# Rescheduling the edge histogram, the two edge permutations and the root-term handling around the two relational convolution layers

A Trainium2 kernel in raw Bass, reviewed for correctness before it was run.

## The reference

~~~python
import numpy as np
import jax
import jax.numpy as jnp
def _softmax(x, axis=-1):
    return jax.nn.softmax(x, axis=axis)
def _gelu(x):
    return jax.nn.gelu(x, approximate=True)
def _silu(x):
    return jax.nn.silu(x)
def _sigmoid(x):
    return jax.nn.sigmoid(x)
def _layernorm(x, axis=-1, eps=1e-05):
    m = jnp.mean(x, axis=axis, keepdims=True)
    v = jnp.var(x, axis=axis, keepdims=True)
    return (x - m) / jnp.sqrt(v + eps)
def _scatter_add(tgt, idx, src, axis=0):
    return tgt.at[idx].add(src)
def _segment_sum(src, seg, n):
    return jax.ops.segment_sum(src, seg, n)
kernel_name = 'mk_gnn_preln_d2_gnn_r32_faad4d'
def setup_inputs(seed: int=0):
    np.random.seed(seed)
    _w = jnp.asarray
    def _rec_inputs():
        import jax
        import jax.numpy as jnp
        _gk = jax.random.key(seed)
        x = -0.0003713 + 1 * jax.random.normal(jax.random.fold_in(_gk, 1), (3125, 256), jnp.float32)
        src = jax.random.randint(jax.random.fold_in(_gk, 2), (50000,), 0, 3125, jnp.int32)
        dst = jnp.minimum((3125 * jax.random.uniform(jax.random.fold_in(_gk, 3), (50000,)) ** 2.0).astype(jnp.int32), 99999)
        _o = jnp.argsort(dst, stable=True)
        src = src[_o]
        dst = dst[_o]
        edge_type_8 = jax.random.randint(jax.random.fold_in(_gk, 12), (50000,), 0, 8, jnp.int32)
        return (x, src, dst, edge_type_8)
    x, src, dst, edge_type_8 = _rec_inputs()
    def _L0_gnn_setup():
        import jax, jax.numpy as jnp
        import numpy as np
        NUM_NODES = 50000
        NUM_EDGES = 25000
        NUM_REL = 8
        DIM = 256
        def _rgcn_conv(x, W, Wroot, b, src, dst, etype):
            N = x.shape[0]
            R = W.shape[0]
            xs = x[src]
            seg = dst * R + etype
            sums = jax.ops.segment_sum(xs, seg, num_segments=N * R)
            cnt = jax.ops.segment_sum(jnp.ones_like(xs[:, 0]), seg, num_segments=N * R)
            mean = sums / jnp.maximum(cnt, 1.0)[:, None]
            mean = mean.reshape(N, R, -1)
            return x @ Wroot + b + jnp.einsum('nrd,rde->ne', mean, W)
        key = jax.random.key(seed)
        ks = jax.random.split(key, 8)
        x = jax.random.normal(ks[0], (NUM_NODES, DIM), dtype=jnp.float32)
        edge_index = jax.random.randint(ks[1], (2, NUM_EDGES), 0, NUM_NODES, dtype=jnp.int64)
        edge_type = jax.random.randint(ks[2], (NUM_EDGES,), 0, NUM_REL, dtype=jnp.int64)
        s = 1.0 / np.sqrt(DIM)
        W1 = jax.random.normal(ks[3], (NUM_REL, DIM, DIM), dtype=jnp.float32) * s
        Wroot1 = jax.random.normal(ks[4], (DIM, DIM), dtype=jnp.float32) * s
        b1 = jnp.zeros((DIM,), dtype=jnp.float32)
        W2 = jax.random.normal(ks[5], (NUM_REL, DIM, DIM), dtype=jnp.float32) * s
        Wroot2 = jax.random.normal(ks[6], (DIM, DIM), dtype=jnp.float32) * s
        b2 = jnp.zeros((DIM,), dtype=jnp.float32)
        return {'x': x, 'edge_index': edge_index, 'edge_type': edge_type, 'W1': W1, 'Wroot1': Wroot1, 'b1': b1, 'W2': W2, 'Wroot2': Wroot2, 'b2': b2}
    _L0_gnn_all = _L0_gnn_setup()
    _L0_gnn_in = {k: v for k, v in _L0_gnn_all.items() if k in ('W1', 'Wroot1', 'b1', 'W2', 'Wroot2', 'b2')}
    del _L0_gnn_all
    def _L1_gnn_setup():
        import jax, jax.numpy as jnp
        import numpy as np
        N_NODES = 50000
        N_EDGES = 50000
        IN_DIM, OUT_DIM, N_HEADS = (256, 64, 4)
        EPS = 1e-12
        key = jax.random.key(seed)
        k1, k2, k3, k4, k5 = jax.random.split(key, 5)
        h = jax.random.normal(k1, (N_NODES, IN_DIM), dtype=jnp.float32)
        edge_index = jax.random.randint(k2, (2, N_EDGES), 0, N_NODES, dtype=jnp.int32)
        W = jax.random.normal(k3, (IN_DIM, OUT_DIM), dtype=jnp.float32) * 0.05
        Wl = jax.random.normal(k4, (N_HEADS, OUT_DIM), dtype=jnp.float32) * 0.05
        Wr = jax.random.normal(k5, (N_HEADS, OUT_DIM), dtype=jnp.float32) * 0.05
        b = jnp.zeros((OUT_DIM,), dtype=jnp.float32)
        return {'h': h, 'W': W, 'Wl': Wl, 'Wr': Wr, 'b': b, 'edge_index': edge_index}
    _L1_gnn_all = _L1_gnn_setup()
    _L1_gnn_in = {k: v for k, v in _L1_gnn_all.items() if k in ('W', 'Wl', 'Wr', 'b')}
    del _L1_gnn_all
    return {'x': x, 'src': src, 'dst': dst, 'edge_type_8': edge_type_8, 'L0_gnn_W1': _L0_gnn_in['W1'], 'L0_gnn_Wroot1': _L0_gnn_in['Wroot1'], 'L0_gnn_b1': _L0_gnn_in['b1'], 'L0_gnn_W2': _L0_gnn_in['W2'], 'L0_gnn_Wroot2': _L0_gnn_in['Wroot2'], 'L0_gnn_b2': _L0_gnn_in['b2'], 'L1_gnn_W': _L1_gnn_in['W'], 'L1_gnn_Wl': _L1_gnn_in['Wl'], 'L1_gnn_Wr': _L1_gnn_in['Wr'], 'L1_gnn_b': _L1_gnn_in['b']}
def reference(x, src, dst, edge_type_8, L0_gnn_W1, L0_gnn_Wroot1, L0_gnn_b1, L0_gnn_W2, L0_gnn_Wroot2, L0_gnn_b2, L1_gnn_W, L1_gnn_Wl, L1_gnn_Wr, L1_gnn_b):
    import jax
    import jax.numpy as jnp
    def _L0_gnn_ref(x, edge_index, edge_type, W1, Wroot1, b1, W2, Wroot2, b2):
        import jax, jax.numpy as jnp
        import numpy as np
        NUM_NODES = 50000
        NUM_EDGES = 25000
        NUM_REL = 8
        DIM = 256
        def _rgcn_conv(x, W, Wroot, b, src, dst, etype):
            N = x.shape[0]
            R = W.shape[0]
            xs = x[src]
            seg = dst * R + etype
            sums = jax.ops.segment_sum(xs, seg, num_segments=N * R)
            cnt = jax.ops.segment_sum(jnp.ones_like(xs[:, 0]), seg, num_segments=N * R)
            mean = sums / jnp.maximum(cnt, 1.0)[:, None]
            mean = mean.reshape(N, R, -1)
            return x @ Wroot + b + jnp.einsum('nrd,rde->ne', mean, W)
        src, dst = (edge_index[0], edge_index[1])
        h = _rgcn_conv(x, W1, Wroot1, b1, src, dst, edge_type)
        h = jax.nn.relu(h)
        h = _rgcn_conv(h, W2, Wroot2, b2, src, dst, edge_type)
        return h
    def _L1_gnn_ref(h, W, Wl, Wr, b, edge_index):
        import jax, jax.numpy as jnp
        import numpy as np
        N_NODES = 50000
        N_EDGES = 50000
        IN_DIM, OUT_DIM, N_HEADS = (256, 64, 4)
        EPS = 1e-12
        N = h.shape[0]
        H = Wl.shape[0]
        x = h @ W
        el = x @ Wl.T
        er = x @ Wr.T
        src, dst = (edge_index[0], edge_index[1])
        e = el[src] + er[dst]
        e = jnp.exp(jax.nn.leaky_relu(e, negative_slope=0.2))
        rowsum = jax.ops.segment_sum(e, src, num_segments=N)
        w = e / jnp.maximum(rowsum, EPS)[src]
        heads = [jax.ops.segment_sum(w[:, hd:hd + 1] * x[dst], src, num_segments=N) for hd in range(H)]
        out = jnp.stack(heads, axis=1)
        out = jax.nn.elu(out + b)
        return out.reshape(N, H * x.shape[1])
    edge_index = jnp.stack([src, dst])
    h = jnp.maximum(_layernorm(x, axis=-1), 0.0)
    x = x + _L0_gnn_ref(h, edge_index, edge_type_8, L0_gnn_W1, L0_gnn_Wroot1, L0_gnn_b1, L0_gnn_W2, L0_gnn_Wroot2, L0_gnn_b2)
    h = jnp.maximum(_layernorm(x, axis=-1), 0.0)
    x = x + _L1_gnn_ref(h, L1_gnn_W, L1_gnn_Wl, L1_gnn_Wr, L1_gnn_b, edge_index)
    return x
_drawn_inputs = setup_inputs
def setup_inputs(seed=0):
    import zlib
    import numpy as np
    out = dict(_drawn_inputs(seed))
    spreads = {'L0_gnn_b1': (0.0, 0.1), 'L0_gnn_b2': (0.0, 0.1), 'L1_gnn_b': (0.0, 0.1)}
    factors = {'L1_gnn_Wl': 8.0, 'L1_gnn_Wr': 8.0}
    for name, (base, spread) in spreads.items():
        noise = np.random.default_rng([zlib.crc32(name.encode()), seed]).standard_normal(out[name].shape)
        drawn = base * np.exp(spread * noise) if base else spread * noise
        out[name] = jnp.asarray(drawn.astype(out[name].dtype))
    for name, factor in factors.items():
        out[name] = (out[name] * factor).astype(out[name].dtype)
    return out
~~~

## The kernel before

This version passed the check below.

Parts that the change does not touch are left out, as marked.

~~~python
from contextlib import ExitStack
import numpy as np
import concourse.bass as bass
from concourse import mybir
F32 = mybir.dt.float32
F16 = mybir.dt.float16
I32 = mybir.dt.int32
U8 = mybir.dt.uint8
ALU = mybir.AluOpType
ACT = mybir.ActivationFunctionType
PE = mybir.EngineType.PE
DVE = mybir.EngineType.DVE
P = 128
SHIFT = 7
def build_gnn(nc, x, src, dst, etype, W1, Wroot1, b1, W2, Wroot2, b2, Wg, Wl, Wr, bg, out):
    N, D = x.shape
    E = src.shape[0]
    R = W1.shape[0]
    OD, HEADS = Wg.shape[1], Wl.shape[0]
    TILES = -(-N // P)
    TAIL = N - (TILES - 1) * P
    KH = D // P
    EP = next(p for p in range(P, 0, -1) if E % p == 0)
    EC = E // EP
    CHUNKS = -(-(E // P + TILES) // 16) * 16
    GROUPS = CHUNKS // 4
    TURNS = GROUPS // 4
    PLAIN_TURNS = 3
    HIST_IN_TURNS = (TILES // 5 - PLAIN_TURNS) * 40
    assert TILES % 5 == 0 and GROUPS % 8 == 0 and EC % 16 == 0
    assert CHUNKS >= EC and CHUNKS >= E // P + TILES and CHUNKS <= 512
    assert KH == 2 and HEADS * OD == D
    YC = R * D // 512
    HC = TILES * R
    TW = OD + HEADS
    AW = D + HEADS
    EPS_LN, EPS_ROW, SLOPE = 1e-5, 1e-12, 0.2
    y_dram = nc.dram_tensor("y_rows", (TILES * P * R, D), F32, kind="Internal").ap()
    tab_dram = nc.dram_tensor("attention_rows", (TILES * P, TW), F32, kind="Internal").ap()
    y_tiles = y_dram.rearrange("(t p r) d -> p t (r d)", p=P, r=R)
    tab_tiles = tab_dram.rearrange("(t p) c -> p t c", p=P)
    with ExitStack() as ctx:
        def sb(name, shape, dt):
            return ctx.enter_context(nc.sbuf_tensor(name, shape, dt))
        def sem(name):
            return ctx.enter_context(nc.semaphore(name))
        bank = [ctx.enter_context(nc.psum_tensor(f"bank{i}", [P, 512], F32)) for i in range(6)]
        turn16 = [ctx.enter_context(nc.psum_tensor(f"turn16_{i}", [P, 1024], F16)) for i in range(2)]
        root_ps, turn_ps, count_ps, hist_ps = bank[2:6]
        perm_ps = [t[:, :].bitcast(F32) for t in turn16]
        iota16 = sb("iota16", [P, 512], F16)
        iota4 = sb("iota4", [P, P, 4], F16)
        lane_no = sb("lane_no", [P, 1], F32)
        ident = sb("ident", [P, P], F32)
# ... lines 55 to 61 left out
        biasg = sb("biasg", [P, OD], F32)
        xb = sb("xb", [P, TILES * D], F32)
        acc = sb("acc", [P, TILES * AW], F32)
        feed = sb("feed", [P, 5, D], F32)
        hT = sb("hT", [P, 5, D], F32)
# ... lines 67 to 76 left out
        el_tab = sb("el_tab", [P, TILES * HEADS], F32)
        src_i = sb("src_i", [EP, EC], I32)
        dst_i = sb("dst_i", [EP, EC], I32)
        et_i = sb("et_i", [EP, EC], I32)
        lists = sb("lists", [EP, 9, CHUNKS], F32)
        tmp_i, tmp2_i, low_i = (lists[:, k, :].bitcast(I32) for k in range(3))
# ... lines 83 to 160 left out
        def at_least(eng, s, value):
            if not (isinstance(value, int) and value <= 0):
                eng.wait_ge(s, value)
        def turns(eng, step, lag, count=GROUPS, ring=4, peel=0):
            first = peel or (2 if lag >= 2 else 1)
            for i in range(first):
# ... lines 167 to 171 left out
            for q in range(lag):
                step(count // ring, q)
        def item(i, q, lag, count=GROUPS, ring=4):
            i2, q2 = i + (q - lag) // ring, (q - lag) % ring
            there = not isinstance(i, int) or 0 <= ring * i2 + q2 < count
            return there, ring * i2 + q2, i2, q2
        def tile_ids(engine, o, g):
# ... lines 179 to 181 left out
            return ids
        def node_tile(t, width=D):
            return bass.ds(t * width, width)
        block = ctx.enter_context(nc.Block())
        @block.sync
        def _(sp):
            sp.dma_start(dst_i[:, :], dst.rearrange("(p c) -> p c", p=EP)).then_inc(e_in, 16)
            sp.dma_start(src_i[:, :], src.rearrange("(p c) -> p c", p=EP)).then_inc(e_in, 16)
            sp.dma_start(et_i[:, :], etype.rearrange("(p c) -> p c", p=EP)).then_inc(e_in, 16)
            sp.wait_ge(const_done, 1)
            sp.dma_start(xb[:, 0:(TILES - 1) * D].rearrange("p (t d) -> p t d", d=D),
                         x[0:(TILES - 1) * P, :].rearrange("(t p) d -> p t d", p=P)).then_inc(x_in, 16)
            sp.dma_start(xb[0:TAIL, (TILES - 1) * D:], x[(TILES - 1) * P:, :]).then_inc(x_in, 16)
            def load_weights(W, Wroot, done):
                for k in range(KH):
# ... lines 197 to 204 left out
            with nc.allow_non_contiguous_dma(reason="two 64 x 4 matrices, turned"):
                sp.dma_start(head_w[:, OD:OD + HEADS], Wr.rearrange("h o -> o h")).then_inc(wg_in, 16)
                sp.dma_start(head_w[:, OD + HEADS:], Wl.rearrange("h o -> o h")).then_inc(wg_in, 16)
            def store_y(layer):
                with sp.Fori(0, TILES) as t:
                    for n in range(YC):
                        sp.wait_ge(y_out, (t + layer * TILES) * YC + n + 1)
                        sp.dma_start(y_tiles[:, bass.ds(t, 1), n * 512:(n + 1) * 512],
                                     ystage[:, n:n + 1, :]).then_inc(y_stored[n], 16)
            store_y(0)
            sp.wait_ge(root_prod, TILES)
            load_weights(W2, Wroot2, w2_in)
            sp.wait_ge(added1, CHUNKS)
            store_y(1)
            for n in range(5):
# ... lines 220 to 222 left out
            for t in range(0, TILES, 5):
# ... lines 224 to 226 left out
                sp.dma_start(out[t * P:(t + full) * P, :].rearrange("(t p) d -> p t d", p=P),
                             xb[:, t * D:(t + full) * D].rearrange("p (t d) -> p t d", d=D)).then_inc(out_stored, 16)
                if last:
                    sp.dma_start(out[(TILES - 1) * P:, :], xb[0:TAIL, (TILES - 1) * D:]).then_inc(out_stored, 16)
            sp.wait_ge(out_stored, 16 * (-(-TILES // 5) + 1))
        @block.gpsimd
        def _(pool):
# ... lines 234 to 239 left out
            def feed_tiles(phase):
                def step(i, q):
# ... lines 242 to 244 left out
                    at_least(pool, turned, t - 4 + phase * TILES)
                    pool.tensor_copy(feed[:, q, :], acc[:, node_tile(t)]).then_inc(fed, 1)
                turns(pool, step, 0, TILES, 5)
            def gather(layer, o, table, ring, used):
                def place(q, g):
                    pool.tensor_copy(idx_ring[:, 4 * q:4 * q + 4], o.idx[:, bass.ds(4 * g, 4)]).then_inc(idx_placed, 1)
                def step(i, q):
                    g = 8 * i + q
                    at_least(pool, used, g - 3)
                    pool.wait_ge(idx_placed, g + 1 + layer * (GROUPS + 1))
                    pool.sem_inc(pool_passed, 1)
                    for u in range(4):
# ... lines 257 to 269 left out
            gather(0, by_dst, y_dram, rows, summed1)
            pool.wait_ge(added1, CHUNKS)
            feed_tiles(1)
            for n in range(YC):
# ... lines 274 to 279 left out
            for n in range(5):
                pool.wait_ge(plus_done, n + 1)
                xs = xb[:, 5 * n * D:5 * (n + 1) * D]
                pool.tensor_tensor(xs, xs, expo[:, (n % 2) * 5 * D:(n % 2 + 1) * 5 * D], ALU.add).then_inc(out_done, 1)
        @block.tensor
        def _(pe):
            def turn_tile(i, q, phase):
                there, t, _, tq = item(i, q, 0, TILES, 5)
                if there:
# ... lines 289 to 292 left out
                    last.then_inc(turned, 1)
            def product_tile(i, q, layer):
                there, t, _, tq = item(i, q, 1, TILES, 5)
                if there:
                    pe.wait_ge(hT_done, t + 1 + layer * TILES)
                    for n in range(YC):
                        at_least(pe, y_out, (t + layer * TILES) * YC + n - 1)
                        for k in range(KH):
                            last = pe.matmul(bank[n % 2][:, :], hT[:, tq, k * P:(k + 1) * P],
                                             w_sb[:, k, n * 512:(n + 1) * 512], start=(k == 0), stop=(k == KH - 1))
                        last.then_inc(y_prod, 1)
                    at_least(pe, root_out, t + layer * TILES)
                    for k in range(KH):
                        last = pe.matmul(root_ps[:, 0:D], hT[:, tq, k * P:(k + 1) * P], wroot_sb[:, k, :],
                                         start=(k == 0), stop=(k == KH - 1))
                    last.then_inc(root_prod, 1)
            def histogram(c4, b):
                pe.wait_ge(hist_ready, c4 + 1)
                for u in range(4):
                    last = pe.matmul(hist_ps[:, 0:HC], lanes[:, b, :, u], wide[:, 4 * b + u, 0:HC],
                                     start=False, stop=False, skip_group_check=True)
                last.then_inc(hist_used, 1)
            def permute(c4, b):
                pe.wait_ge(perm_ready, c4 + 1)
                pe.wait_ge(perm_hi, c4 + 1)
                for u in range(4):
                    pe.matmul(perm_ps[0][:, 0:CHUNKS], lanes_hi[:, b, :, u], wide[:, 4 * b + u, :],
                              start=False, stop=False, skip_group_check=True)
                    last = pe.matmul(perm_ps[1][:, 0:CHUNKS], lanes_lo[:, b, :, u], wide[:, 4 * b + u, :],
                                     start=False, stop=False, skip_group_check=True)
                last.then_inc(perm_used, 1)
            def open_sum(ps, width):
                pe.matmul(ps[:, 0:width], zeros16[:, 0:P], zeros16[:, 0:width], start=True, stop=False,
                          skip_group_check=True)
            def sum_counts(n):
                pe.wait_ge(counts_ready, n + 1)
                at_least(pe, counts_read, n)
                pe.matmul(count_ps[:, 0:TILES], ones[0:EP, :], n_in[:, :], start=True, stop=True)
                pe.matmul(count_ps[:, TILES:2 * TILES], before[0:EP, :], n_in[:, :],
                          start=True, stop=True).then_inc(counts_summed, 1)
            pe.wait_ge(const_done, 1)
            sum_counts(0)
            pe.wait_ge(w1_in, 16 * (KH + 1))
            def layer1(i, q):
                turn_tile(i, q, 0)
                product_tile(i, q, 0)
            for q in range(5):
                layer1(0, q)
            sum_counts(1)
            with pe.Fori(1, PLAIN_TURNS) as i:
                for q in range(5):
                    layer1(i, q)
            open_sum(hist_ps, HC)
            with pe.Fori(PLAIN_TURNS, TILES // 5) as i:
                for q in range(5):
                    layer1(i, q)
                    for k in range(8):
                        histogram((i - PLAIN_TURNS) * 40 + q * 8 + k, (q * 8 + k) % 4)
            layer1(TILES // 5, 0)
            with pe.Fori(HIST_IN_TURNS // 4, EC // 16) as i:
                for b in range(4):
                    histogram(4 * i + b, b)
            open_sum(perm_ps[0], CHUNKS)
            open_sum(perm_ps[1], CHUNKS)
            with pe.Fori(0, GROUPS // 4) as i:
                for b in range(4):
                    permute(4 * i + b, b)
            pe.wait_ge(rcnt_done, 1)
            pe.wait_ge(order_done, 1)
            def turn_hot(g, gq, ready, read_out, done):
                pe.wait_ge(ready, g + 1)
                at_least(pe, read_out, g - 1)
                for u in range(4):
                    last = pe.transpose(turn16[gq % 2][:, u * P:(u + 1) * P], hot16[:, 4 * gq + u, :], ident16[:, :])
                last.then_inc(done, 1)
            def look_up(g, gq, ids, table, width, ready, used, done):
                pe.wait_ge(ready, g + 1)
                at_least(pe, used, g - 1)
                for u in range(4):
                    last = pe.matmul(bank[4 + gq % 2][:, u * width:(u + 1) * width],
                                     hotT[:, gq % 2, u * P:(u + 1) * P], table[:, node_tile(ids[u], width)],
                                     start=True, stop=True)
                last.then_inc(done, 1)
            def sum_rows(g, gi, gq, layer, ready, added, done):
                pe.wait_ge(ready, g + 1)
                at_least(pe, added, 4 * (g - 1))
                for u in range(4):
                    s = 4 * gq + u
                    pe.wait_ge(landed[s], 16 * (gi + 1 + layer * TURNS))
                    last = pe.matmul(bank[2 * (gq % 2) + u // 2][:, (u % 2) * D:(u % 2 + 1) * D],
                                     hot[:, s, :], rows[:, s, :], start=True, stop=True)
                last.then_inc(done, 1)
            def step1(i, q):
                there, g, _, gq = item(i, q, 0)
                if there:
                    turn_hot(g, gq, hot_ready, hotT_done, turnT)
                there, g, _, gq = item(i, q, 1)
                if there:
                    look_up(g, gq, tile_ids(PE, by_dst, g), rcnt, R, hotT_done, picked, looked)
                there, g, gi, gq = item(i, q, 3)
                if there:
                    sum_rows(g, gi, gq, 0, hot_w, added1, summed1)
            turns(pe, step1, 3)
            pe.wait_ge(w2_in, 16 * (KH + 1))
            def layer2(i, q):
                turn_tile(i, q, 1)
                product_tile(i, q, 1)
            turns(pe, layer2, 1, TILES, 5)
            open_sum(perm_ps[0], CHUNKS)
            open_sum(perm_ps[1], CHUNKS)
            def step2(i, q):
                there, g, gi, gq = item(i, q, 1)
                if there:
                    sum_rows(g, gi, gq, 1, hot2, added2, summed2)
                    permute(g + GROUPS, gq)
            turns(pe, step2, 1)
            pe.wait_ge(wg_in, 48)
            def table_rows(i, q):
                turn_tile(i, q, 2)
                there, t, _, tq = item(i, q, 1, TILES, 5)
                if there:
                    pe.wait_ge(hT_done, t + 1 + 2 * TILES)
                    at_least(pe, x1_out, t)
                    for k in range(KH):
                        last = pe.matmul(bank[0][0:OD, 0:P], wg_sb[:, k, :], hT[:, tq, k * P:(k + 1) * P],
                                         start=(k == 0), stop=(k == KH - 1))
                    last.then_inc(x1_prod, 1)
                there, t, _, tq = item(i, q, 2, TILES, 5)
                if there:
                    pe.wait_ge(x1_out, t + 1)
                    at_least(pe, tab_out, t)
                    pe.matmul(bank[1][:, 0:TW + HEADS], x1T[:, tq, :], head_w[:, :],
                              start=True, stop=True).then_inc(tab_prod, 1)
            turns(pe, table_rows, 2, TILES, 5)
            pe.wait_ge(tab_out, TILES)
            pe.wait_ge(order_done, 2)
            def step3(i, q):
# ... lines 430 to 439 left out
                if there:
                    look_up(g, gq, tile_ids(PE, by_src, g), el_tab, HEADS, hotT3, z_done, looked3)
                there, g, _, gq = item(i, q, 0)
                if there:
                    turn_hot(g, gq, hot3, hotT3, turnT3)
            turns(pe, step3, 4)
        @block.scalar
        def _(act):
            def square_roots(n):
                act.wait_ge(stats_done, n + 1)
                act.activation(rstd[:, :], mv[:, :, 1], ACT.Sqrt, bias=eps_col[:, 0:1]).then_inc(sqrt_done, 1)
            def turned_out(i, q, phase):
                there, t, _, tq = item(i, q, 0, TILES, 5)
                if there:
                    act.wait_ge(turned, t + 1 + phase * TILES)
                    if phase < 2:
                        at_least(act, root_prod, t - 4 + phase * TILES)
                    else:
                        at_least(act, x1_prod, t - 4)
                    act.activation(hT[:, tq, :], turn_ps[:, 0:D], ACT.Relu).then_inc(hT_done, 1)
            def pieces_out(i, q, layer):
                there, t, _, tq = item(i, q, 1, TILES, 5)
                if there:
                    for n in range(YC):
                        act.wait_ge(y_prod, (t + layer * TILES) * YC + n + 1)
                        at_least(act, y_stored[n], 16 * (t + layer * TILES))
                        act.activation(ystage[:, n, :], bank[n % 2][:, :], ACT.Copy).then_inc(y_out, 1)
                    if layer == 0:
                        act.wait_ge(root_prod, t + 1)
                        act.activation(acc[:, node_tile(t)], root_ps[:, 0:D], ACT.Copy).then_inc(root_out, 1)
            def high_lanes(g, b, o, before_):
                act.wait_ge(perm_lane, g + before_ + 1)
                for u in range(4):
                    last = act.activation(lanes_hi[:, b, :, u], lanes[:, b, :, u], ACT.Copy,
                                          scale=o.hi[:, bass.ds(4 * g + u, 1)])
                last.then_inc(perm_hi, 1)
            act.wait_ge(const_done, 1)
            square_roots(0)
            def layer1(i, q):
                turned_out(i, q, 0)
                pieces_out(i, q, 0)
            turns(act, layer1, 1, TILES, 5)
            turns(act, lambda i, q: high_lanes(4 * i + q, q, by_dst, 0), 0)
            def hot_turned(g, gq, turned_, used):
                act.wait_ge(turned_, g + 1)
                at_least(act, used, g - 1)
                return act.activation(hotT[:, gq % 2, :], turn16[gq % 2][:, 0:512], ACT.Copy)
            def step1(i, q):
                there, g, _, gq = item(i, q, 0)
                if there:
                    hot_turned(g, gq, turnT, looked).then_inc(hotT_done, 1)
                there, g, _, gq = item(i, q, 2)
                if there:
                    act.wait_ge(picked, g + 1)
                    at_least(act, summed1, g - 3)
                    for u in range(4):
                        last = act.activation(hot[:, 4 * gq + u, :], hot16[:, 4 * gq + u, :], ACT.Copy,
                                              scale=weight[:, bass.ds(4 * g + u, 1)])
                    last.then_inc(hot_w, 1)
            turns(act, step1, 2)
            def layer2(i, q):
                turned_out(i, q, 1)
                pieces_out(i, q, 1)
            turns(act, layer2, 1, TILES, 5)
            turns(act, lambda i, q: high_lanes(4 * i + q, q, by_src, GROUPS), 0)
            square_roots(1)
            def table_rows(i, q):
                turned_out(i, q, 2)
                there, t, _, tq = item(i, q, 1, TILES, 5)
                if there:
                    act.wait_ge(x1_prod, t + 1)
                    at_least(act, tab_prod, t - 4)
                    act.activation(x1T[:, tq, :], bank[0][0:OD, 0:P], ACT.Copy).then_inc(x1_out, 1)
            turns(act, table_rows, 1, TILES, 5, 2)
            def step3(i, q):
                there, g, _, gq = item(i, q, 2)
                if there:
# ... lines 517 to 519 left out
                    act.activation(hot[:, 4 * gq:4 * gq + 4, :], hot16[:, 4 * gq:4 * gq + 4, :],
                                   ACT.Copy).then_inc(hot3_w, 1)
                there, g, _, gq = item(i, q, 0)
                if there:
                    hot_turned(g, gq, turnT3, looked3).then_inc(hotT3, 1)
            turns(act, step3, 2)
            for n in range(5):
                act.wait_ge(value_done, n + 1)
                at_least(act, out_done, n - 1)
                e5 = expo[:, (n % 2) * 5 * D:(n % 2 + 1) * 5 * D].rearrange("p (t d) -> p t d", t=5)
                v5 = acc[:, :].rearrange("p (t c) -> p t c", c=AW)[:, 5 * n:5 * n + 5, 0:D]
                act.activation(e5, v5, ACT.Relu, scale=-1.0).then_inc(below, 1)
                act.wait_ge(below, 2 * n + 1)
                act.activation(e5, e5, ACT.Exp, scale=-1.0).then_inc(below, 1)
                act.wait_ge(below, 2 * n + 2)
                act.activation(e5, e5, ACT.Copy, bias=-1.0).then_inc(exp_done, 1)
        @block.vector
        def _(dve):
# ... lines 538 to 557 left out
            def conv_row():
                link(dve.scalar_tensor_tensor(out=tmp_i[:, real], in0=src_i[:, :], scalar=float(R), in1=et_i[:, :],
                                              op0=ALU.mult, op1=ALU.add))
                return tmp_i[:, real]
            def count(n, o, key, payload):
                link(dve.tensor_scalar(tmp_i[:, real], key, SHIFT, None, ALU.arith_shift_right))
                link(dve.tensor_copy(tile_f[:, real], tmp_i[:, real]))
# ... lines 565 to 581 left out
                link(dve.tensor_scalar(o.lo[:, real], pos[:, real], 1.0, None, ALU.add))
            def place(n, o):
                dve.wait_ge(counts_summed, n + 1)
                link(dve.tensor_scalar(tot_i[:, :], count_ps[:, 0:TILES], float(P - 1), None, ALU.add))
# ... lines 586 to 591 left out
                dve.nop().then_inc(counts_read, 1)
                link(dve.tensor_scalar(start[:, :], start[:, :], -1.0, None, ALU.add))
                link(dve.memset(pos[:, :], -1.0))
                link(dve.memset(tid_f[:, :], 0.0))
                for k in range(TILES):
                    link(dve.tensor_tensor_scan(run[:, k % 2, :], o.member[:, k, :], zeros16[0:EP, :],
                                                start[0:EP, k:k + 1], ALU.add, ALU.add))
                    link(dve.copy_predicated(pos[:, :], o.member[:, k, :], run[:, k % 2, :]))
                    link(dve.scalar_tensor_tensor(out=tid_f[:, :], in0=iota16[0:1, 0:CHUNKS], scalar=cend[0:1, k:k + 1],
                                                  in1=tid_f[:, :], op0=ALU.is_ge, op1=ALU.add))
                link(dve.tensor_scalar(o.tid[:, :], tid_f[:, :], float(TILES - 1), None, ALU.min))
                link(dve.tensor_copy(tmp_i[:, :], pos[:, :]))
# ... lines 604 to 606 left out
                link(dve.tensor_copy(o.lane[:, :], tmp2_i[:, :]))
            def four(columns, g):
                return columns[:, bass.ds(4 * g, 4)].unsqueeze(1).broadcast_to([EP, P, 4])
            def columns(g, b, o, before_):
                at_least(dve, perm_used, g + before_ - 3)
                dve.tensor_tensor(lanes[:, b, :, :], iota4[0:EP, :, :], four(o.lane, g),
# ... lines 613 to 619 left out
            def finish_order(o, n):
                dve.wait_ge(perm_used, GROUPS * (n + 1))
                hi, lo = perm_ps[0][:, 0:CHUNKS], perm_ps[1][:, 0:CHUNKS]
                link(dve.tensor_scalar(slot_i[:, :], lo, -1.0, 0.0, ALU.add, ALU.max))
                link(dve.tensor_scalar(slot2_i[:, :], slot_i[:, :], SHIFT, None, ALU.arith_shift_right))
                link(dve.scalar_tensor_tensor(out=o.idx[:, 0:CHUNKS], in0=hi, scalar=16.0, in1=slot2_i[:, :],
                                              op0=ALU.mult, op1=ALU.add))
                link(dve.tensor_scalar(empty[:, :], lo, 0.0, None, ALU.is_equal))
                link(dve.tensor_scalar(slot2_i[:, :], slot_i[:, :], P - 1, None, ALU.bitwise_and))
                link(dve.scalar_tensor_tensor(out=o.loc[:, :], in0=empty[:, :], scalar=-float(P), in1=slot2_i[:, :],
                                              op0=ALU.mult, op1=ALU.add))
                if n == 0:
                    link(dve.tensor_scalar(slot2_i[:, :], o.idx[:, 0:CHUNKS], R - 1, None, ALU.bitwise_and))
                    link(dve.tensor_copy(et_f[:, :], slot2_i[:, :]))
                dve.nop().then_inc(order_done, 1)
            link(dve.memset(zeros16[:, :], 0.0))
            link(dve.memset(xb[:, (TILES - 1) * D:], 0.0))
            link(dve.memset(eps_col[:, :], EPS_LN))
            link(dve.memset(ones[:, :], 1.0))
            link(dve.memset(tile_f[:, :], -1.0))
            for o in orders:
                link(dve.memset(o.hi[:, :], 0.0))
                link(dve.memset(o.lo[:, :], 0.0))
                link(dve.memset(o.idx[:, CHUNKS:], 0))
            dve.wait_ge(pool_const, 3)
            link(dve.tensor_scalar(ident[:, :], iota16[:, 0:P], lane_no[:, 0:1], None, ALU.is_equal))
            link(dve.tensor_scalar(ident16[:, :], iota16[:, 0:P], lane_no[:, 0:1], None, ALU.is_equal))
            link(dve.tensor_scalar(before[:, :], iota16[:, 0:P], lane_no[:, 0:1], None, ALU.is_gt))
            link(dve.tensor_scalar(head_w[:, 0:OD], iota16[0:OD, 0:OD], lane_no[0:OD, 0:1], None, ALU.is_equal))
            dve.nop().then_inc(const_done, 1)
            dve.wait_ge(e_in, 48)
            count(0, by_dst, dst_i[:, :], conv_row)
            dve.wait_ge(x_in, 32)
            norm_tiles(0)
            count(1, by_src, src_i[:, :], lambda: dst_i[:, :])
            place(0, by_dst)
            place(1, by_src)
            dve.wait_ge(b_in, 48)
            def hist_block(i, b):
                g = 4 * i + b
                at_least(dve, hist_used, g - 3)
                dve.tensor_tensor(lanes[:, b, :, :], iota4[0:EP, :, :], four(low16, g), ALU.is_equal)
                for u in range(4):
                    last = dve.tensor_scalar(wide[:, 4 * b + u, 0:HC], iota16[0:EP, 0:HC],
                                             tile_rel[:, bass.ds(4 * g + u, 1)], None, ALU.is_equal)
                last.then_inc(hist_ready, 1)
                if b == 3:
                    dve.wait_ge(root_out, i + 1)
                    at_tile = acc[:, node_tile(i)]
                    dve.tensor_tensor(at_tile, at_tile, bias1[:, :], ALU.add)
            turns(dve, hist_block, 0, EC // 4, 4)
            dve.wait_ge(hist_used, EC // 4)
            turns(dve, lambda i, q: columns(4 * i + q, q, by_dst, 0), 0)
            link(dve.tensor_scalar(rcnt[:, :], hist_ps[:, 0:HC], 1.0, None, ALU.max))
            link(dve.reciprocal(rcnt[:, :], rcnt[:, :]))
            dve.nop().then_inc(rcnt_done, 1)
            finish_order(by_dst, 0)
            def add_sum(g, u, ids, source, added, target, width):
                at_least(dve, added, 4 * g + u)
                to = target[:, node_tile(ids[u], width)]
                dve.tensor_tensor(to, source, to, ALU.add).then_inc(added, 1)
            def conv_sum(gq, u):
                return bank[2 * (gq % 2) + u // 2][:, (u % 2) * D:(u % 2 + 1) * D]
            def step1(i, q):
                there, g, _, gq = item(i, q, 0)
                if there:
                    at_least(dve, hot_w, g - 3)
                    for u in range(4):
                        last = dve.tensor_scalar(hot16[:, 4 * gq + u, :], iota16[:, 0:P],
                                                 by_dst.loc[:, bass.ds(4 * g + u, 1)], None, ALU.is_equal)
                    last.then_inc(hot_ready, 1)
                there, g, _, gq = item(i, q, 2)
                if there:
                    dve.wait_ge(looked, g + 1)
                    at_least(dve, picked, g)
                    for u in range(4):
                        last = dve.scalar_tensor_tensor(out=trash[:, u, :], in0=iota16[:, 0:R],
                                                        scalar=et_f[:, bass.ds(4 * g + u, 1)],
                                                        in1=bank[4 + gq % 2][:, u * R:(u + 1) * R], op0=ALU.is_equal,
                                                        op1=ALU.mult, accum_out=weight[:, bass.ds(4 * g + u, 1)])
                    last.then_inc(picked, 1)
                there, g, _, gq = item(i, q, 4)
                if there:
                    ids = tile_ids(DVE, by_dst, g)
                    dve.wait_ge(summed1, g + 1)
                    for u in range(4):
                        add_sum(g, u, ids, conv_sum(gq, u), added1, acc, D)
            turns(dve, step1, 4)
            with dve.Fori(0, TILES) as t:
                dve.tensor_tensor(xb[:, node_tile(t)], xb[:, node_tile(t)], bias2[:, :], ALU.add)
            link(dve.drain())
            def root2(i, q):
                t = 5 * i + q
                dve.wait_ge(root_prod, t + 1 + TILES)
                dve.tensor_tensor(xb[:, node_tile(t)], root_ps[:, 0:D], xb[:, node_tile(t)],
                                  ALU.add).then_inc(root_out, 1)
            turns(dve, root2, 0, TILES, 5)
            dve.wait_ge(root_out, 2 * TILES)
            def step2(i, q):
                here, g, _, gq = item(i, q, 0)
                there2, g2, _, gq2 = item(i, q, 2)
                if there2:
                    ids = tile_ids(DVE, by_dst, g2)
                if here:
                    at_least(dve, summed2, g - 3)
                if there2:
                    dve.wait_ge(summed2, g2 + 1)
                for u in range(4):
                    if here:
                        last = dve.tensor_scalar(hot[:, 4 * gq + u, :], iota16[:, 0:P],
                                                 by_dst.loc[:, bass.ds(4 * g + u, 1)],
                                                 weight[:, bass.ds(4 * g + u, 1)], ALU.is_equal, ALU.mult)
                        if u == 3:
                            last.then_inc(hot2, 1)
                    if there2:
                        add_sum(g2, u, ids, conv_sum(gq2, u), added2, xb, D)
                if here:
                    columns(g, gq, by_src, GROUPS)
            turns(dve, step2, 2)
            dve.wait_ge(added2, CHUNKS)
            norm_tiles(1)
            finish_order(by_src, 1)
            def table_rows(i, q):
                t = 5 * i + q
                dve.wait_ge(tab_prod, t + 1)
                dve.tensor_copy(tabst[:, bass.ds(t, 1), :].rearrange("p a c -> p (a c)"), bank[1][:, 0:TW])
                dve.tensor_copy(el_tab[:, node_tile(t, HEADS)], bank[1][:, TW:TW + HEADS]).then_inc(tab_out, 1)
            turns(dve, table_rows, 0, TILES, 5)
            dve.wait_ge(fed, 3 * TILES)
            link(dve.memset(acc[:, :], 0.0))
            def scores(g, gi, gq):
                for u in range(4):
# ... lines 752 to 754 left out
                dve.tensor_tensor(zbuf[:, gq, :, :],
                                  bank[4 + gq % 2][:, 0:4 * HEADS].rearrange("p (u h) -> p u h", u=4),
                                  arows[:, 4 * gq:4 * gq + 4, OD:TW], ALU.add).then_inc(z_sum, 1)
                dve.wait_ge(z_sum, g + 1)
                zf = zbuf[:, gq, :, :].rearrange("p u h -> p (u h)")
                dve.scalar_tensor_tensor(out=zf, in0=zf, scalar=SLOPE, in1=zf, op0=ALU.mult,
                                         op1=ALU.max).then_inc(z_done, 1)
            def step3(i, q):
# ... lines 763 to 766 left out
                if there5:
                    ids = tile_ids(DVE, by_src, g5)
                if here:
                    at_least(dve, hot3_w, g - 3)
                for u in range(4):
                    if here:
                        ins = dve.tensor_scalar(hot16[:, 4 * gq + u, :], iota16[:, 0:P],
                                                by_src.loc[:, bass.ds(4 * g + u, 1)], None, ALU.is_equal)
                        if u == 3:
                            ins.then_inc(hot3, 1)
# ... lines 777 to 797 left out
            for n in range(6):
                if n < 5:
# ... lines 800 to 802 left out
                    dve.tensor_tensor(v, v, biasg[:, :].unsqueeze(1).unsqueeze(1).broadcast_to([P, 5, HEADS, OD]),
                                      ALU.add).then_inc(value_done, 1)
                if n:
                    dve.wait_ge(exp_done, n)
                    e5 = expo[:, ((n - 1) % 2) * 5 * D:((n - 1) % 2 + 1) * 5 * D].rearrange("p (t d) -> p t d", t=5)
                    v5 = av[:, 5 * n - 5:5 * n, 0:D]
                    dve.scalar_tensor_tensor(out=e5, in0=v5, scalar=0.0, in1=e5, op0=ALU.max,
                                             op1=ALU.add).then_inc(plus_done, 1)
_INS = ["x", "src", "dst", "edge_type_8", "L0_gnn_W1", "L0_gnn_Wroot1", "L0_gnn_b1", "L0_gnn_W2", "L0_gnn_Wroot2",
        "L0_gnn_b2", "L1_gnn_W", "L1_gnn_Wl", "L1_gnn_Wr", "L1_gnn_b"]
def kernel(**inputs):
# ... lines 814 to 817 left out
    for name in _INS:
        a = np.ascontiguousarray(inputs[name])
        arrays[f"in_{name}"] = a
        args.append(nc.dram_tensor(f"in_{name}", a.shape, mybir.dt.from_np(a.dtype), kind="ExternalInput").ap())
    shape = inputs["x"].shape
    args.append(nc.dram_tensor("out_0", shape, F32, kind="ExternalOutput").ap())
# ... lines 824 to 827 left out
~~~

## The change

The change fills TensorE's first layer with more of the index work. The histogram starts one turn earlier, and its last 20 groups, together with the first 20 permutation groups of the by-destination order, run inside the last full turn of tiles. Counting and placing the by-source order moves off the front of the kernel, to just after the first layer's sums. The bias add for layer 1 rides in the permutation loop on VectorE. In layer 2, ScalarE copies the root product out of PSUM into `acc`, so TensorE need not wait for VectorE.

~~~diff
--- before.py
+++ after.py
@@ -24,11 +24,14 @@
     EC = E // EP
     CHUNKS = -(-(E // P + TILES) // 16) * 16
     GROUPS = CHUNKS // 4
     TURNS = GROUPS // 4
-    PLAIN_TURNS = 3
-    HIST_IN_TURNS = (TILES // 5 - PLAIN_TURNS) * 40
-    assert TILES % 5 == 0 and GROUPS % 8 == 0 and EC % 16 == 0
+    PLAIN_TURNS = 2
+    FULL_TURNS = TILES // 5 - 1
+    assert TILES % 5 == 0 and TILES == GROUPS // 4 - 1 and GROUPS % 8 == 0 and EC % 16 == 0
+    HIST_LAST = [8, 8, EC // 4 - (FULL_TURNS - PLAIN_TURNS) * 40 - 16, 0, 0]
+    PERM_LAST = [0, 0, 4, 8, 8]
+    assert HIST_LAST[2] > 0 and sum(PERM_LAST) % 4 == 0 and PERM_LAST.count(0) == 2
     assert CHUNKS >= EC and CHUNKS >= E // P + TILES and CHUNKS <= 512
     assert KH == 2 and HEADS * OD == D
     YC = R * D // 512
     HC = TILES * R
@@ -337,25 +340,29 @@
                 turn_tile(i, q, 0)
                 product_tile(i, q, 0)
             for q in range(5):
                 layer1(0, q)
-            sum_counts(1)
             with pe.Fori(1, PLAIN_TURNS) as i:
                 for q in range(5):
                     layer1(i, q)
             open_sum(hist_ps, HC)
-            with pe.Fori(PLAIN_TURNS, TILES // 5) as i:
+            with pe.Fori(PLAIN_TURNS, FULL_TURNS) as i:
                 for q in range(5):
                     layer1(i, q)
                     for k in range(8):
                         histogram((i - PLAIN_TURNS) * 40 + q * 8 + k, (q * 8 + k) % 4)
-            layer1(TILES // 5, 0)
-            with pe.Fori(HIST_IN_TURNS // 4, EC // 16) as i:
-                for b in range(4):
-                    histogram(4 * i + b, b)
             open_sum(perm_ps[0], CHUNKS)
             open_sum(perm_ps[1], CHUNKS)
-            with pe.Fori(0, GROUPS // 4) as i:
+            for q in range(5):
+                layer1(FULL_TURNS, q)
+                for k in range(HIST_LAST[q]):
+                    c4 = (FULL_TURNS - PLAIN_TURNS) * 40 + sum(HIST_LAST[:q]) + k
+                    histogram(c4, c4 % 4)
+                for k in range(PERM_LAST[q]):
+                    c4 = sum(PERM_LAST[:q]) + k
+                    permute(c4, c4 % 4)
+            layer1(TILES // 5, 0)
+            with pe.Fori(sum(PERM_LAST) // 4, GROUPS // 4) as i:
                 for b in range(4):
                     permute(4 * i + b, b)
             pe.wait_ge(rcnt_done, 1)
             pe.wait_ge(order_done, 1)
@@ -396,9 +403,15 @@
             pe.wait_ge(w2_in, 16 * (KH + 1))
             def layer2(i, q):
                 turn_tile(i, q, 1)
                 product_tile(i, q, 1)
-            turns(pe, layer2, 1, TILES, 5)
+            for q in range(5):
+                layer2(0, q)
+            sum_counts(1)
+            with pe.Fori(1, TILES // 5) as i:
+                for q in range(5):
+                    layer2(i, q)
+            layer2(TILES // 5, 0)
             open_sum(perm_ps[0], CHUNKS)
             open_sum(perm_ps[1], CHUNKS)
             def step2(i, q):
                 there, g, gi, gq = item(i, q, 1)
@@ -463,11 +476,10 @@
                     for n in range(YC):
                         act.wait_ge(y_prod, (t + layer * TILES) * YC + n + 1)
                         at_least(act, y_stored[n], 16 * (t + layer * TILES))
                         act.activation(ystage[:, n, :], bank[n % 2][:, :], ACT.Copy).then_inc(y_out, 1)
-                    if layer == 0:
-                        act.wait_ge(root_prod, t + 1)
-                        act.activation(acc[:, node_tile(t)], root_ps[:, 0:D], ACT.Copy).then_inc(root_out, 1)
+                    act.wait_ge(root_prod, t + 1 + layer * TILES)
+                    act.activation(acc[:, node_tile(t)], root_ps[:, 0:D], ACT.Copy).then_inc(root_out, 1)
             def high_lanes(g, b, o, before_):
                 act.wait_ge(perm_lane, g + before_ + 1)
                 for u in range(4):
                     last = act.activation(lanes_hi[:, b, :, u], lanes[:, b, :, u], ACT.Copy,
@@ -650,11 +662,9 @@
             dve.wait_ge(e_in, 48)
             count(0, by_dst, dst_i[:, :], conv_row)
             dve.wait_ge(x_in, 32)
             norm_tiles(0)
-            count(1, by_src, src_i[:, :], lambda: dst_i[:, :])
             place(0, by_dst)
-            place(1, by_src)
             dve.wait_ge(b_in, 48)
             def hist_block(i, b):
                 g = 4 * i + b
                 at_least(dve, hist_used, g - 3)
@@ -662,15 +672,17 @@
                 for u in range(4):
                     last = dve.tensor_scalar(wide[:, 4 * b + u, 0:HC], iota16[0:EP, 0:HC],
                                              tile_rel[:, bass.ds(4 * g + u, 1)], None, ALU.is_equal)
                 last.then_inc(hist_ready, 1)
-                if b == 3:
-                    dve.wait_ge(root_out, i + 1)
-                    at_tile = acc[:, node_tile(i)]
+            turns(dve, hist_block, 0, EC // 4, 4)
+            def permute_dst(i, q):
+                columns(4 * i + q, q, by_dst, 0)
+                if q == 3 and not isinstance(i, int):
+                    dve.wait_ge(root_out, i)
+                    at_tile = acc[:, node_tile(i - 1)]
                     dve.tensor_tensor(at_tile, at_tile, bias1[:, :], ALU.add)
-            turns(dve, hist_block, 0, EC // 4, 4)
             dve.wait_ge(hist_used, EC // 4)
-            turns(dve, lambda i, q: columns(4 * i + q, q, by_dst, 0), 0)
+            turns(dve, permute_dst, 0)
             link(dve.tensor_scalar(rcnt[:, :], hist_ps[:, 0:HC], 1.0, None, ALU.max))
             link(dve.reciprocal(rcnt[:, :], rcnt[:, :]))
             dve.nop().then_inc(rcnt_done, 1)
             finish_order(by_dst, 0)
@@ -704,18 +716,20 @@
                     dve.wait_ge(summed1, g + 1)
                     for u in range(4):
                         add_sum(g, u, ids, conv_sum(gq, u), added1, acc, D)
             turns(dve, step1, 4)
+            dve.wait_ge(added1, CHUNKS)
+            count(1, by_src, src_i[:, :], lambda: dst_i[:, :])
+            place(1, by_src)
             with dve.Fori(0, TILES) as t:
                 dve.tensor_tensor(xb[:, node_tile(t)], xb[:, node_tile(t)], bias2[:, :], ALU.add)
             link(dve.drain())
             def root2(i, q):
                 t = 5 * i + q
-                dve.wait_ge(root_prod, t + 1 + TILES)
-                dve.tensor_tensor(xb[:, node_tile(t)], root_ps[:, 0:D], xb[:, node_tile(t)],
-                                  ALU.add).then_inc(root_out, 1)
+                dve.wait_ge(root_out, t + 1 + TILES)
+                dve.tensor_tensor(xb[:, node_tile(t)], acc[:, node_tile(t)], xb[:, node_tile(t)], ALU.add)
             turns(dve, root2, 0, TILES, 5)
-            dve.wait_ge(root_out, 2 * TILES)
+            link(dve.drain())
             def step2(i, q):
                 here, g, _, gq = item(i, q, 0)
                 there2, g2, _, gq2 = item(i, q, 2)
                 if there2:
~~~

## The check

The check is the build for the chip, then a run in the instruction-level simulator with its race detector on. The run must end, and the outputs must be finite and agree with the reference within bounds. The ways it can end:

A. it passes
B. a data race: two accesses to the same memory (SBUF, PSUM or DRAM) that nothing orders, a PSUM bank conflict among them
C. a semaphore race: a wait that different increments can meet, or an increment or clear that is not ordered with a wait and can change what the wait sees
D. deadlock or hang: instructions wait on each other for ever, whether the build finds the cycle, the simulator stops, or the run times out
E. NaN or inf turns up in an output or on the way
F. wrong values: finite, but they differ from the reference by more than the check allows
G. a read of memory that was never written or still holds another tile's data, or an access out of bounds
H. the build refuses the kernel: no space, an operand or instruction that the hardware rules do not allow, or a check of the builder such as low-precision accumulation
I. the chip stops the program with an error

## The review, before the run

Numbers: TILES = 25, EP = 125, EC = 400, CHUNKS = 416, GROUPS = 104, TURNS = 26, FULL_TURNS = 4. HIST_LAST = [8, 8, 4, 0, 0] and PERM_LAST = [0, 0, 4, 8, 8], so the new asserts hold (25 == 26 - 1).

**Trip counts.** Histogram: two loop turns of 40 plus 20 give 100 = EC // 4. Permutation: 20 straight-line groups plus `Fori(5, 26)` times 4 give 104. Slots `c4 % 4` agree with the producer's `b`. Safe.

**PSUM.** `perm_ps` are the two `turn16` banks. Layer 1 uses banks 0 and 1 for products, 2 for root, 3 for turning and 5 for the histogram. `open_sum(perm_ps[...])` before the last turn touches nothing live. Safe.

**`lanes` and `wide` shared by histogram and permutation.** VectorE still has `dve.wait_ge(hist_used, EC // 4)` before `permute_dst`. TensorE issues histogram groups 96 to 99 before `permute(0)` in the same step, so this wait can be met. Safe.

**Bias in `permute_dst`.** The loop runs i = 1..25, adding to tiles 0..24 after `dve.wait_ge(root_out, i)`. All 25 tiles are covered once.

**Layer 2 root.** ScalarE is now the only incrementer of `root_out`. `root2` waits for `t + 1 + TILES`, and TensorE reuses `root_ps` after `root_out`. The write to `acc` follows Pool's read through fed, turned, hT and root_prod. Consistent.

**`sum_counts(1)`.** TensorE reaches it after `layer2(0, 0..4)`. VectorE increments `counts_ready` after `added1`, which does not depend on layer 2. Bank 4 is idle there. No cycle.

**`perm_hi`, the least trustworthy place.** `permute` begins with `pe.wait_ge(perm_ready, c4 + 1)` and `pe.wait_ge(perm_hi, c4 + 1)`. The producer of `perm_hi` is ScalarE's `high_lanes`, ending in `last.then_inc(perm_hi, 1)`. ScalarE's program is untouched here:

`turns(act, layer1, 1, TILES, 5)`
`turns(act, lambda i, q: high_lanes(4 * i + q, q, by_dst, 0), 0)`

So the first `perm_hi` increment comes only after ScalarE has finished `turned_out` and `pieces_out` for all 25 tiles. Each engine runs its own in-order stream and meets the others only through semaphores (the Trainium skill, "Trainium Architecture — The Big Picture"). Nothing can bring `high_lanes` forward.

TensorE in the last full turn:
- At `layer1(4, 2)` it turns tile 22 (`turned` = 23), multiplies tile 21 and runs histogram groups 96 to 99.
- It then enters `permute(0, 0)` and waits for `perm_hi >= 1`. Tiles 23 and 24 are turned only at q = 3 and q = 4, behind this wait.

ScalarE:
- At (4, 2) it handles `turned >= 23` and the pieces of tile 21, all available.
- At (4, 3) it executes `act.wait_ge(turned, t + 1 + phase * TILES)` with t = 23, needing `turned >= 24`. Only TensorE's `turn_tile(4, 3)` supplies that. `perm_hi` is still 0.

VectorE sees `hist_used` = 100 and fills columns 0 to 3. Column 4 then waits for `perm_used >= 1`, which TensorE never gives. Pool stops on `turned` in `feed_tiles`, and SP in `store_y` on `y_out`. No other engine supplies `perm_hi` in the code shown: `lanes_hi` is written by ScalarE.

The old order was sound because all permutations came after `layer1(TILES // 5, 0)`, when ScalarE could drain its loop. The new one needs `high_lanes` for groups 0 to 19 interleaved into ScalarE's steps (4, 2) to (4, 4).

**Something earlier?** Before this point the layer 1 data paths are those of the version that passed. The moved work removes VectorE instructions and TensorE's `sum_counts(1)`, issues the `open_sum` calls sooner, or starts histogram groups sooner, these still gated by `hist_ready`. No new unordered access and no illegal operand appears.

Chances: A 2%, B 2%, C 1%, D 92%, E 0.5%, F 1%, G 0.5%, H 1%, I 0%.

Forecast: D

## The result

The version deadlocked.

~~~text
DeadlockException: Deadlock detected!
simulate(): machine quiescent with 21 timeline(s) still parked — deadlock:
  core 0 I-10346: parked on SemWait { wait: SyncWait { sync_type: semaphore, id: 116, ant_name: Some("y_out"), wait_mode: sem_ge_reg, wait_value: None, wait_reg: Some("SP_tmp_74") }, receive_overhead_ns: 0 }
  core 0 I-10643: parked on SemWait { wait: SyncWait { sync_type: semaphore, id: 132, ant_name: Some("perm_used"), wait_mode: sem_ge_reg, wait_value: None, wait_reg: Some("DVE_tmp_6765") }, receive_overhead_ns: 11 }
  core 0 I-2299: parked on DeviceAcquire { device: Engine { engine: PE, component: WAIT_STAGE }, role: OTHER, parts: DeviceParts { mask: 65535, mode: 0 } }
  core 0 I-2299: parked on SemWait { wait: SyncWait { sync_type: semaphore, id: 131, ant_name: Some("perm_hi"), wait_mode: sem_ge_imm, wait_value: Some(1), wait_reg: None }, receive_overhead_ns: 29 }
  core 0 I-2300: parked on DeviceAcquire { device: Engine { engine: PE, component: WAIT_STAGE }, role: OTHER, parts: DeviceParts { mask: 65535, mode: 0 } }
  core 0 I-2301: parked on DeviceAcquire { device: Engine { engine: PE, component: WAIT_STAGE }, role: OTHER, parts: DeviceParts { mask: 65535, mode: 0 } }
  core 0 I-2302: parked on DeviceAcquire { device: Engine { engine: PE, component: WAIT_STAGE }, role: OTHER, parts: DeviceParts { mask: 65535, mode: 0 } }
  core 0 I-2303: parked on DeviceAcquire { device: Engine { engine: PE, component: WAIT_STAGE }, role: OTHER, parts: DeviceParts { mask: 65535, mode: 0 } }
  core 0 I-2304: parked on DeviceAcquire { device: Engine { engine: PE, component: WAIT_STAGE }, role: OTHER, parts: DeviceParts { mask: 65535, mode: 0 } }
  core 0 I-2305: parked on DeviceAcquire { device: Engine { engine: PE, component: WAIT_STAGE }, role: OTHER, parts: DeviceParts { mask: 65535, mode: 0 } }
  core 0 I-2306: parked on DeviceAcquire { device: Engine { engine: PE, component: WAIT_STAGE }, role: OTHER, parts: DeviceParts { mask: 65535, mode: 0 } }
  core 0 I-268: parked on SemWait { wait: SyncWait { sync_type: semaphore, id: 133, ant_name: Some("order_done"), wait_mode: sem_ge_imm, wait_value: Some(1), wait_reg: None }, receive_overhead_ns: 8 }
  core 0 I-4975: parked on SemWait { wait: SyncWait { sync_type: semaphore, id: 113, ant_name: Some("turned"), wait_mode: sem_ge_reg, wait_value: None, wait_reg: Some("Activation_tmp_4971") }, receive_overhead_ns: 4 }
  Core 0: PE waits for ACT, ACT waits for PE.
  The program has branches, so an instruction said to be still to come may never run.
[cut]
~~~

## The repair

A later version passed the same check. Against the failing version:

~~~diff
--- before.py
+++ after.py
@@ -484,20 +484,32 @@
                 for u in range(4):
                     last = act.activation(lanes_hi[:, b, :, u], lanes[:, b, :, u], ACT.Copy,
                                           scale=o.hi[:, bass.ds(4 * g + u, 1)])
                 last.then_inc(perm_hi, 1)
             act.wait_ge(const_done, 1)
             square_roots(0)
             def layer1(i, q):
                 turned_out(i, q, 0)
                 pieces_out(i, q, 0)
-            turns(act, layer1, 1, TILES, 5)
-            turns(act, lambda i, q: high_lanes(4 * i + q, q, by_dst, 0), 0)
+            for q in range(5):
+                layer1(0, q)
+            with act.Fori(1, FULL_TURNS) as i:
+                for q in range(5):
+                    layer1(i, q)
+            for q in range(5):
+                layer1(FULL_TURNS, q)
+                for k in range(PERM_LAST[q]):
+                    c4 = sum(PERM_LAST[:q]) + k
+                    high_lanes(c4, c4 % 4, by_dst, 0)
+            layer1(TILES // 5, 0)
+            with act.Fori(sum(PERM_LAST) // 4, GROUPS // 4) as i:
+                for b in range(4):
+                    high_lanes(4 * i + b, b, by_dst, 0)
             def hot_turned(g, gq, turned_, used):
                 act.wait_ge(turned_, g + 1)
                 at_least(act, used, g - 1)
                 return act.activation(hotT[:, gq % 2, :], turn16[gq % 2][:, 0:512], ACT.Copy)
             def step1(i, q):
                 there, g, _, gq = item(i, q, 0)
                 if there:
                     hot_turned(g, gq, turnT, looked).then_inc(hotT_done, 1)
                 there, g, _, gq = item(i, q, 2)
~~~

## Why

The fault is a cycle between TensorE and ScalarE. The change moved 20 permutation groups into TensorE's last full turn of layer 1. It left the ScalarE work that feeds them behind all of layer 1.

**TensorE's order.** With FULL_TURNS = 4 and `PERM_LAST = [0, 0, 4, 8, 8]`, the step `layer1(4, 2)` turns tile 22 and multiplies tile 21. Histogram groups 96 to 99 follow, then `permute(0, 0)`. That call holds `pe.wait_ge(perm_hi, c4 + 1)`, which is `perm_hi >= 1`. Only after it, in `layer1(4, 3)`, comes the turning of tile 23, which raises `turned` to 24.

**ScalarE's order.** `turns(act, layer1, 1, TILES, 5)` comes first. In it, step (4, 3) holds `act.wait_ge(turned, t + 1 + phase * TILES)` with t = 23, so it needs 24. After the whole loop comes `turns(act, lambda i, q: high_lanes(4 * i + q, q, by_dst, 0), 0)`, whose `last.then_inc(perm_hi, 1)` gives the first increment.

So TensorE's wait for `perm_hi` stands before its raise of `turned` to 24. ScalarE's wait for that raise stands before its first raise of `perm_hi`. Each waits for what the other does later.

The report agrees. It shows I-2299 parked on `perm_hi` with `wait_mode: sem_ge_imm, wait_value: Some(1)`. Only a straight-line `permute` with c4 = 0 gives that, since the later loop would use a register. The `turned` waiter uses `Activation_tmp_4971`, as a wait inside a `Fori` would. The summary says "PE waits for ACT, ACT waits for PE."

The other waits follow from this:
- VectorE is on `perm_used`. `at_least(dve, perm_used, g + before_ - 3)` first bites at g = 4 and needs 1.
- SP is on `y_out`. ScalarE stopped before the pieces of tile 22, which leaves 22 * 4 = 88, and the first store of tile 22 needs 89.
- `order_done` waits for `finish_order`, which VectorE has not reached.

**The repair.** It touches only ScalarE's program. The line that breaks the cycle is `high_lanes(c4, c4 % 4, by_dst, 0)`, placed after `layer1(FULL_TURNS, q)` for `PERM_LAST[q]` groups. ScalarE now raises `perm_hi` for groups 0 to 3 after step (4, 2) and before it waits for tile 23. Groups 4 to 11 and 12 to 19 follow steps (4, 3) and (4, 4), the same order as on TensorE.

The split into `layer1(0, q)`, `act.Fori(1, FULL_TURNS)`, the unrolled turn and `layer1(TILES // 5, 0)` repeats the old steps and makes room for those calls. The new start `sum(PERM_LAST) // 4` = 5 keeps the count right: 20 + 21 * 4 = 104. Starting at 0 would give 124, and the second permutation counts on from GROUPS.

This is a cure: no wait is removed or loosened, and in ScalarE's program the `perm_hi` increment now stands before the `turned` wait that depends on it.

The repair leaves the rest of the change alone: the earlier histogram, the moved `sum_counts(1)`, `count(1, ...)` and `place(1, by_src)`, the bias in `permute_dst`, and the `root_out` handling. The later version passed with all of it, so it is not part of the fault.

**Not settled.** The list of parked waits is cut and register values are not printed. The middle of `turns` and the line that parks on `order_done` are left out above.

## On a chip

The same hang is to be expected on a chip (not run). Each engine runs its own in-order stream and meets the others only through semaphores, and the Trainium skill, "Debugging Trainium Hangs", gives an unsatisfiable set of semaphore waits as a usual cause of a kernel that never returns. TensorE's reorder window gives no way out: by the Trainium skill, "TensorE: Matmul & The Clock Gate", it only pulls weight loads ahead and keeps matmuls in program order.

## The review in hindsight

The review was right in letter and cause. The deciding step was to ask who increments `perm_hi`, to note that ScalarE's order of `layer1` and `high_lanes` was untouched by the change, and to walk both engines through steps (4, 2) and (4, 3). It predicted `perm_hi >= 1` on TensorE, `turned` on ScalarE, `perm_used` on VectorE and `y_out` on SP, and the report shows all four.

One side remark does not hold: "Pool stops on `turned` in `feed_tiles`". It did not work out the number. The wait is `at_least(pool, turned, t - 4 + phase * TILES)`, which for the last tile, t = 24, needs 20, while TensorE has already raised `turned` to 23. In phase 0 that line cannot hold Pool here.

In the printed part of the report the only `turned` waiter uses an Activation register. A separate wait on `order_done` for 1 is parked. It is probably Pool's, since TensorE has not reached its own `order_done` wait and the other engines are accounted for. The remark did not bear on the forecast.

## What to carry to other kernels

When work on one engine is moved earlier in its stream, list every semaphore that work waits on and find where the engine that raises it does so in its own program. Moving only the consumer is a deadlock if the producer's increment stands behind a wait for something the consumer does after the moved work. Check that the increment stands ahead of every such wait. The repair here did it by placing producer and consumer in the same steps on both engines, and the order within each step has to be checked too. Then recount the increments, so that the remaining loop starts where the moved part ended.
